# A change to a kernel

A Trainium2 kernel in raw Bass. Each change is traced through the code before it is run; then its result is given, and at the end why.

## The kernel

This version passes the check below. Parts that the changes do not touch are left out, as marked.

~~~python
from contextlib import ExitStack
import math
import numpy as np
import concourse.bass as bass
from concourse import mybir
ALU = mybir.AluOpType
ACT = mybir.ActivationFunctionType
AX = mybir.AxisListType
F32 = mybir.dt.float32
F32R = mybir.dt.float32r
BF16 = mybir.dt.bfloat16
I32 = mybir.dt.int32
U8 = mybir.dt.uint8
P = 128
S = 64
B2 = 2
H = 16
DH = P // H
RING = 4
EPS = 1e-5
MASKED = -(2.0 ** 100)
def wait(eng, sem, n, last=None):
    if isinstance(n, int):
        if last is not None:
            n = min(n, last)
        if n <= 0:
            return
    eng.wait_ge(sem, n)
def run_steps(eng, count, depth, ring, step):
    head = depth + ring
    assert depth % ring == 0 and (count - head) % ring == 0 and count >= head
    for i in range(head):
        step(i, i % ring)
    if count > head:
        with eng.Fori(0, (count - head) // ring) as turn:
            for r in range(ring):
                step(turn * ring + (head + r), r)
    for i in range(count, count + depth):
        step(i, i % ring)
def rel_bucket(rp, buckets=32, max_distance=128):
    nb = buckets // 2
    out = (rp > 0).astype(np.int32) * nb
    rp = np.abs(rp)
    exact = nb // 2
    large = exact + (np.log(np.maximum(rp, 1).astype(np.float32) / np.float32(exact))
                     / np.float32(math.log(max_distance / exact)) * np.float32(nb - exact)).astype(np.int32)
    return out + np.where(rp < exact, rp, np.minimum(large, nb - 1))
class Core:
    pass
def allocate(c, nc, ctx, NT):
    c.nc, c.NT = nc, NT
    c.sb = lambda name, shape, dt=F32: ctx.enter_context(nc.sbuf_tensor(name, shape, dt))
    c.x = c.sb("x_all", [P, NT, P])
    c.stats = c.sb("ln_stats", [P, NT, 6])
    c.rstd = c.sb("ln_rstd", [P, NT])
    c.nmr = c.sb("ln_neg_mean_rstd", [P, NT])
    c.ln_tmp = c.sb("ln_tmp", [P, 3, NT])
    c.ident = c.sb("ident", [P, P])
    c.ident_bf = c.sb("ident_bf", [P, P], BF16)
    c.head_of_row = c.sb("head_of_row", [P, 4])
    c.ones_row = c.sb("ones_row", [1, P])
# ... lines 62 to 68 left out
            def made_next(instruction):
                nonlocal n
                n += 1
                instruction.then_inc(made, 1)
                pool.wait_ge(made, n)
# ... lines 74 to 91 left out
        def _(sp):
            for dst, src in parts[:half]:
                sp.dma_start(dst, src).then_inc(s_sp, 16)
            sp.wait_ge(s_sp, 16 * half)
        @block.scalar
        def _(act):
            for dst, src in parts[half:]:
                act.dma_start(dst, src).then_inc(s_act, 16)
            if parts[half:]:
                act.wait_ge(s_act, 16 * (len(parts) - half))
def load_x(c, x_dram, sems):
    NT = c.NT
    CH = 8
# ... lines 105 to 109 left out
        def _(sp):
            for q in range(NT // CH):
                sp.dma_start(c.x[:, q * CH:(q + 1) * CH, :],
                             x_dram[q * CH * P:(q + 1) * CH * P, :].rearrange("(t p) d -> p t d", p=P)
                             ).then_inc(landed[q], 16)
        @block.vector
        def _(dve):
            for q in range(NT // CH):
                dve.wait_ge(landed[q], 16)
                for t in range(q * CH, (q + 1) * CH):
                    dve.bn_stats(c.stats[:, t, :], c.x[:, t, :]).then_inc(stats_made, 1)
            dve.wait_ge(stats_made, NT)
# ... lines 122 to 147 left out
        def _(act):
            act.wait_ge(var_made, 1)
            act.activation(diff, var, ACT.Sqrt).then_inc(root_made, 1)
def attention(c, name, sems, w, linear=False, mask=None, key_mask=False, rel=None, scale=1.0,
# ... lines 152 to 154 left out
    DEPTH = 8
    NE = 4 if moe else 1
    masked = mask is not None
    with ExitStack() as ctx:
        sb = lambda n, shape, dt=F32: ctx.enter_context(nc.sbuf_tensor(f"{name}_{n}", shape, dt))
        pb = lambda n, shape: ctx.enter_context(nc.psum_tensor(f"{name}_{n}", shape, F32))
# ... lines 161 to 171 left out
        PT = sb("probs_T", [P, 2, 8, P])
# ... lines 173 to 199 left out
        def at(i, r, lag):
            u = i - lag
            if not isinstance(u, int) or 0 <= u < NT:
                yield u, (r - lag) % RING
        def turns(u, s, n):
            return (u - s) * (n // RING) + n
# ... lines 206 to 475 left out
def split_weights(c, name, parts, sems):
    nc = c.nc
    with ExitStack() as ctx:
        staged = [ctx.enter_context(nc.sbuf_tensor(f"{name}_staged{i}", shape, F32))
# ... lines 480 to 485 left out
        def _(act):
            for t, (shape, _, hi, lo) in zip(staged, parts):
                act.activation(hi, t[tuple(slice(None) for _ in shape)], ACT.Copy).then_inc(hi_made, 1)
        @block.vector
        def _(dve):
            for i, (t, (shape, _, hi, lo)) in enumerate(zip(staged, parts)):
                dve.wait_ge(hi_made, i + 1)
                dve.tensor_tensor(lo, t[tuple(slice(None) for _ in shape)], hi, ALU.subtract).then_inc(lo_made, 1)
            dve.wait_ge(lo_made, len(parts))
def products(pe, out, whi, wlo, xhi, xlo, first=True, last=True):
    pe.matmul(out, whi, xlo, start=first, stop=False, skip_group_check=True)
    pe.matmul(out, wlo, xhi, start=False, stop=False, skip_group_check=True)
    return pe.matmul(out, whi, xhi, start=False, stop=last, skip_group_check=True)
GT = 4
N4 = GT * P
class Front:
    def __init__(self, c, name, ctx, sems):
        nc = c.nc
        self.c = c
        self.xhat = ctx.enter_context(nc.sbuf_tensor(name + "_xhat", [P, 2, GT, P], F32))
        self.xh = ctx.enter_context(nc.sbuf_tensor(name + "_xh", [P, 2, N4], F32R))
        self.xl = ctx.enter_context(nc.sbuf_tensor(name + "_xl", [P, 2, N4], F32R))
        self.psT = ctx.enter_context(nc.psum_tensor(name + "_psT", [P, N4], F32))
        self.xhat_made, self.xT_done = sems(name + "_xhat_made"), sems(name + "_xT_done")
        self.hi_made, self.lo_made = sems(name + "_xh_made"), sems(name + "_xl_made")
    def vector_norm(self, dve, u, s):
        wait(dve, self.xT_done, u - 1)
        for k in range(GT):
            t = u * GT + k
            last = dve.tensor_scalar(self.xhat[:, s, k, :], self.c.x[:, t, :], self.c.rstd[:, bass.ds(t, 1)],
                                     self.c.nmr[:, bass.ds(t, 1)], ALU.mult, ALU.add)
        last.then_inc(self.xhat_made, 1)
    def tensor_transpose(self, pe, u, s):
        wait(pe, self.xhat_made, u + 1)
        wait(pe, self.lo_made, u)
        for k in range(GT):
            last = pe.transpose(self.psT[:, P * k:P * k + P], self.xhat[:, s, k, :], self.c.ident[:, :])
        last.then_inc(self.xT_done, 1)
    def scalar_hi(self, act, u, s):
        wait(act, self.xT_done, u + 1)
        act.activation(self.xh[:, s, :], self.psT[:, :], ACT.Copy).then_inc(self.hi_made, 1)
    def vector_lo(self, dve, u, s):
        wait(dve, self.hi_made, u + 1)
        dve.tensor_tensor(self.xl[:, s, :], self.psT[:, :], self.xh[:, s, :], ALU.subtract).then_inc(self.lo_made, 1)
def steps_of(NG):
    def at(i, r, lag):
        u = i - lag
        if not isinstance(u, int) or 0 <= u < NG:
            yield u, (r - lag) % 2
    return at
def gate_logits(c, name, sems, gate, bias, E):
    nc, NG = c.nc, c.NT // GT
    with ExitStack() as ctx:
        f = Front(c, name, ctx, sems)
        lT = ctx.enter_context(nc.sbuf_tensor(name + "_logitsT", [P, 2, N4], F32))
        psL = ctx.enter_context(nc.psum_tensor(name + "_psL", [P, N4], F32))
        psG = ctx.enter_context(nc.psum_tensor(name + "_psG", [P, N4], F32))
        l_done, l_kept = sems(name + "_l_done"), sems(name + "_l_kept")
        g_done, g_kept, cleared = sems(name + "_g_done"), sems(name + "_g_kept"), sems(name + "_cleared")
        block = ctx.enter_context(nc.Block())
        at = steps_of(NG)
        @block.vector
        def _(dve):
            def step(i, r):
                for u, s in at(i, r, 3):
                    wait(dve, g_done, u + 1)
                    dve.tensor_copy(c.logits[:, bass.ds(u * GT, GT), 0:E],
                                    psG[:, :].rearrange("p (t e) -> p t e", e=P)[:, :, 0:E]).then_inc(g_kept, 1)
                for u, s in at(i, r, 0):
                    f.vector_norm(dve, u, s)
                for u, s in at(i, r, 1):
                    wait(dve, l_done, u - 1)
                    f.vector_lo(dve, u, s)
            run_steps(dve, NG, 4, 2, step)
            dve.wait_ge(g_kept, NG)
        @block.gpsimd
        def _(pool):
            pool.memset(lT[:, :, :], 0.0).then_inc(cleared, 1)
        @block.scalar
        def _(act):
            act.wait_ge(cleared, 1)
            def step(i, r):
                for u, s in at(i, r, 1):
                    wait(act, l_done, u - 1)
                    f.scalar_hi(act, u, s)
                for u, s in at(i, r, 2):
                    wait(act, l_done, u + 1)
                    wait(act, g_done, u - 1)
                    act.activation(lT[0:E, s, :], psL[0:E, :], ACT.Identity, bias=bias).then_inc(l_kept, 1)
            run_steps(act, NG, 4, 2, step)
        @block.tensor
        def _(pe):
            def step(i, r):
                for u, s in at(i, r, 1):
                    f.tensor_transpose(pe, u, s)
                for u, s in at(i, r, 2):
                    wait(pe, f.lo_made, u + 1)
                    wait(pe, l_kept, u)
                    products(pe, psL[0:E, :], gate[0], gate[1], f.xh[:, s, :], f.xl[:, s, :]).then_inc(l_done, 1)
                for u, s in at(i, r, 3):
                    wait(pe, l_kept, u + 1)
                    wait(pe, g_kept, u)
                    for k in range(GT):
                        last = pe.transpose(psG[:, P * k:P * k + P], lT[:, s, P * k:P * k + P], c.ident[:, :])
                    last.then_inc(g_done, 1)
            run_steps(pe, NG, 4, 2, step)
def chain(eng, sem):
    n = 0
    def run(instruction):
        nonlocal n
        n += 1
        instruction.then_inc(sem, 1)
        eng.wait_ge(sem, n)
    return run
def soft_moe(c, name, sems, ew_hi, ew_lo, eb_blocks, E=8, THRESHOLD=0.1, HALF=4):
    nc, NT, NG = c.nc, c.NT, c.NT // GT
    with ExitStack() as ctx:
        block = ctx.enter_context(nc.Block())
        red = ctx.enter_context(nc.sbuf_tensor(name + "_red", [P, NT], F32))
        less, ex, step = sems(name + "_less"), sems(name + "_exp"), sems(name + "_gates")
        L = c.logits[:, :, 0:E]
        R = red[:, :].unsqueeze(2).broadcast_to([P, NT, E])
        @block.vector
        def _(dve):
            run = chain(dve, step)
            run(dve.tensor_reduce(red[:, :], L, AX.X, ALU.max))
            dve.tensor_tensor(L, L, R, ALU.subtract).then_inc(less, 1)
            dve.wait_ge(ex, 1)
            run(dve.tensor_reduce(red[:, :], L, AX.X, ALU.add))
            run(dve.reciprocal(red[:, :], red[:, :]))
            run(dve.tensor_tensor(L, L, R, ALU.mult))
            run(dve.scalar_tensor_tensor(out=L, in0=L, scalar=THRESHOLD, in1=L, op0=ALU.is_ge, op1=ALU.mult))
            run(dve.tensor_reduce(red[:, :], L, AX.X, ALU.add))
            run(dve.scalar_tensor_tensor(out=red[:, :], in0=red[:, :], scalar=0.0, in1=red[:, :],
                                         op0=ALU.is_equal, op1=ALU.add))
            run(dve.reciprocal(red[:, :], red[:, :]))
            run(dve.tensor_tensor(L, L, R, ALU.mult))
        @block.scalar
        def _(act):
            act.wait_ge(less, 1)
            act.activation(L, L, ACT.Exp).then_inc(ex, 1)
    with ExitStack() as ctx:
        f = Front(c, name, ctx, sems)
        wq = ctx.enter_context(nc.sbuf_tensor(name + "_w4", [P, 2, GT * E], F32))
        wT = ctx.enter_context(nc.sbuf_tensor(name + "_w4T", [GT * E, 2, P], F32))
        psE = ctx.enter_context(nc.psum_tensor(name + "_psE", [P, 2, E * P], F32))
        psW = ctx.enter_context(nc.psum_tensor(name + "_psW", [P, N4], F32))
        psB = ctx.enter_context(nc.psum_tensor(name + "_psB", [P, N4], F32))
        wq_made, wT_done, wT_kept = sems(name + "_w4_made"), sems(name + "_w4T_done"), sems(name + "_w4T_kept")
        bias_done, bias_summed = sems(name + "_bias_done"), sems(name + "_bias_summed")
        parts = ctx.enter_context(nc.sbuf_tensor(name + "_parts", [P, 2, HALF, P], F32))
        e_done, summed, stats_made = sems(name + "_e_done"), sems(name + "_summed"), sems(name + "_stats")
        added0 = sems(name + "_added0")
        parts_made, folded, parts_summed = sems(name + "_parts_made"), sems(name + "_folded"), sems(name + "_psummed")
        block = ctx.enter_context(nc.Block())
        at = steps_of(NG)
        SUMS = E - HALF
        @block.tensor
        def _(pe):
            def step(i, r):
                for k in range(GT):
                    for u, s in at(i, r, 1):
                        if k == 0:
                            wait(pe, wT_kept, u + 1)
                            wait(pe, bias_summed, u)
                            pe.matmul(psB[:, :], wT[:, s, :], eb_blocks, start=True, stop=True
                                      ).then_inc(bias_done, 1)
                            wait(pe, f.lo_made, u + 1)
                        t = u * GT + k
                        tok = slice(P * k, P * k + P)
                        wait(pe, summed, (t - 1) * SUMS)
                        wait(pe, parts_made, t - 1)
                        for half in (1, 0):
                            cols = slice(512 * half, 512 * half + 512)
                            out = psE[:, k % 2, cols]
                            pe.matmul(out, f.xl[:, s, tok], ew_hi[:, cols], start=True, stop=False,
                                      skip_group_check=True)
                            pe.matmul(out, f.xh[:, s, tok], ew_lo[:, cols], start=False, stop=False,
                                      skip_group_check=True)
                            mm = pe.matmul(out, f.xh[:, s, tok], ew_hi[:, cols], start=False, stop=True,
                                           skip_group_check=True)
                            mm.then_inc(e_done, 1)
                    if k == 1:
                        for u, s in at(i, r, 0):
                            f.tensor_transpose(pe, u, s)
                            wait(pe, wq_made, u + 1)
                            wait(pe, wT_kept, u)
                            pe.transpose(psW[0:GT * E, 0:P], wq[:, s, :], c.ident[:, :]).then_inc(wT_done, 1)
            run_steps(pe, NG, 2, 2, step)
        @block.scalar
        def _(act):
            def step(i, r):
                for k in range(GT):
                    for u, s in at(i, r, 1):
                        t = u * GT + k
                        wait(act, e_done, 2 * t + 1)
                        wait(act, parts_summed, t - 1)
                        for j in range(HALF):
                            e = SUMS + j
                            last = act.activation(parts[:, k % 2, j, :], psE[:, k % 2, P * e:P * e + P], ACT.Copy,
                                                  scale=c.logits[:, t, e:e + 1])
                        last.then_inc(parts_made, 1)
                    if k == 1:
                        for u, s in at(i, r, 0):
                            wait(act, e_done, 2 * (u - 1) * GT)
                            f.scalar_hi(act, u, s)
                            wait(act, wT_done, u + 1)
                            wait(act, bias_done, u - 1)
                            act.activation(wT[:, s, :], psW[0:GT * E, 0:P], ACT.Copy).then_inc(wT_kept, 1)
            run_steps(act, NG, 2, 2, step)
        @block.gpsimd
        def _(pool):
            def step(i, r):
                for k in range(GT):
                    for u, s in at(i, r, 1):
                        t = u * GT + k
                        wait(pool, parts_made, t + 1)
                        pool.tensor_tensor(parts[:, k % 2, 0:2, :], parts[:, k % 2, 0:2, :],
                                           parts[:, k % 2, 2:4, :], ALU.add).then_inc(folded, 1)
                        wait(pool, folded, t + 1)
                        wait(pool, summed, (t + 1) * SUMS)
                        pool.tensor_tensor(c.x[:, t, :], c.x[:, t, :], parts[:, k % 2, 0, :], ALU.add
                                           ).then_inc(added0, 1)
                        wait(pool, added0, t + 1)
                        pool.tensor_tensor(c.x[:, t, :], c.x[:, t, :], parts[:, k % 2, 1, :], ALU.add
                                           ).then_inc(parts_summed, 1)
            run_steps(pool, NG, 2, 2, step)
        @block.vector
        def _(dve):
            def step(i, r):
                for k in range(GT):
                    for u, s in at(i, r, 1):
                        if k == 0:
                            wait(dve, bias_done, u + 1)
                            dve.tensor_tensor(c.x[:, bass.ds(u * GT, GT), :],
                                              psB[:, :].rearrange("p (t d) -> p t d", d=P),
                                              c.x[:, bass.ds(u * GT, GT), :], ALU.add).then_inc(bias_summed, 1)
                            wait(dve, bias_summed, u + 1)
                        t = u * GT + k
                        wait(dve, e_done, 2 * t + 2)
                        for e in range(SUMS):
                            if e:
                                wait(dve, summed, t * SUMS + e)
                            dve.scalar_tensor_tensor(out=c.x[:, t, :], in0=psE[:, k % 2, P * e:P * e + P],
                                                     scalar=c.logits[:, t, e:e + 1], in1=c.x[:, t, :],
                                                     op0=ALU.mult, op1=ALU.add).then_inc(summed, 1)
                    for u, s in at(i, r, 2):
                        t = u * GT + k
                        wait(dve, parts_summed, t + 1)
                        dve.bn_stats(c.stats[:, t, :], c.x[:, t, :]).then_inc(stats_made, 1)
                    for u, s in at(i, r, 0):
                        if k == 0:
                            f.vector_norm(dve, u, s)
                            wait(dve, wT_done, u - 1)
                            dve.tensor_copy(wq[:, s, :].rearrange("p (t e) -> p t e", e=E),
                                            c.logits[:, bass.ds(u * GT, GT), 0:E]).then_inc(wq_made, 1)
                        if k == 2:
                            wait(dve, e_done, 2 * (u - 1) * GT)
                            f.vector_lo(dve, u, s)
            run_steps(dve, NG, 2, 2, step)
            dve.wait_ge(stats_made, NT)
def routed_relu(c, name, sems, gd, w1, b1, w2, out_bias, HC=4):
    nc, NT, NG = c.nc, c.NT, c.NT // GT
    UNITS = 3 * HC
    with ExitStack() as ctx:
        f = Front(c, name, ctx, sems)
        sb = lambda n, shape, dt=F32: ctx.enter_context(nc.sbuf_tensor(f"{name}_{n}", shape, dt))
        pb = lambda n, shape: ctx.enter_context(nc.psum_tensor(f"{name}_{n}", shape, F32))
        sem = lambda n: sems(f"{name}_{n}")
        eh, el = sb("eh", [P, 2, 2, N4], F32R), sb("el", [P, 2, 2, N4], F32R)
        h = sb("h", [P, 2, N4])
        hh, hl = sb("hh", [P, 2, N4], F32R), sb("hl", [P, 2, N4], F32R)
        ysb = sb("y", [P, 2, N4])
        psD, psH, psY, psO = pb("D", [P, N4]), pb("H", [P, 2, N4]), pb("Y", [P, 2, N4]), pb("O", [P, N4])
        d_done, masked = sem("d_done"), sem("masked")
        h_done, h_kept, hh_made, hl_made = sem("h_done"), sem("h_kept"), sem("hh_made"), sem("hl_made")
        used, y_done, y_kept, o_done = sem("used"), sem("y_done"), sem("y_kept"), sem("o_done")
        based, summed, stats_made, split0 = sem("based"), sem("summed"), sem("stats"), sem("split0")
        block = ctx.enter_context(nc.Block())
        at = steps_of(NG)
        @block.tensor
        def _(pe):
            def second(u, s, q):
                n = u * UNITS + q
                wait(pe, hl_made, n + 1)
                if q == 0:
                    wait(pe, y_kept, u - 1)
                mm = products(pe, psY[:, s, :], w2[0][:, q, :], w2[1][:, q, :], hh[:, q % 2, :], hl[:, q % 2, :],
                              first=q == 0, last=q == UNITS - 1)
                mm.then_inc(used, 1)
            def step(i, r):
                for q in range(UNITS):
                    for u, s in at(i, r, 1):
                        n = u * UNITS + q
                        if q == 0:
                            wait(pe, split0, u + 1)
                        wait(pe, h_kept, n - 1)
                        e = q // HC
                        xh, xl = (f.xh[:, s, :], f.xl[:, s, :]) if e == 2 else (eh[:, s, e, :], el[:, s, e, :])
                        products(pe, psH[:, q % 2, :], w1[0][:, q * P:q * P + P], w1[1][:, q * P:q * P + P],
                                 xh, xl).then_inc(h_done, 1)
                        if q >= 2:
                            second(u, s, q - 2)
                    for u, s in at(i, r, 2):
                        if q < 2:
                            second(u, s, q + UNITS - 2)
                        if q == 3:
                            wait(pe, y_kept, u + 1)
                            wait(pe, summed, u * GT)
                            for k in range(GT):
                                mm = pe.transpose(psO[:, P * k:P * k + P], ysb[:, s, P * k:P * k + P],
                                                  c.ident[:, :])
                            mm.then_inc(o_done, 1)
                    for u, s in at(i, r, 0):
                        if q == 5:
                            f.tensor_transpose(pe, u, s)
                        if q == 8:
                            wait(pe, f.lo_made, u + 1)
                            wait(pe, masked, 2 * u)
                            products(pe, psD[:, :], gd[0], gd[1], f.xh[:, s, :], f.xl[:, s, :]).then_inc(d_done, 1)
            run_steps(pe, NG, 2, 2, step)
        @block.scalar
        def _(act):
            def step(i, r):
                for q in range(UNITS):
                    for u, s in at(i, r, 1):
                        n = u * UNITS + q
                        wait(act, h_done, n + 1)
                        wait(act, hh_made, n - 1)
                        wait(act, hl_made, n - 1)
                        act.activation(h[:, q % 2, :], psH[:, q % 2, :], ACT.Relu, bias=b1[:, q:q + 1]
                                       ).then_inc(h_kept, 1)
                    for u, s in at(i, r, 2):
                        if q == 1:
                            wait(act, used, u * UNITS + UNITS)
                            wait(act, o_done, u - 1)
                            act.activation(ysb[:, s, :], psY[:, s, :], ACT.Copy).then_inc(y_kept, 1)
                    for u, s in at(i, r, 0):
                        if q == 5:
                            wait(act, h_done, (u - 1) * UNITS)
                            f.scalar_hi(act, u, s)
            run_steps(act, NG, 2, 2, step)
        @block.gpsimd
        def _(pool):
            def step(i, r):
                for q in range(UNITS):
                    for u, s in at(i, r, 1):
                        n = u * UNITS + q
                        wait(pool, hh_made, n + 1)
                        wait(pool, used, n - 1)
                        pool.tensor_tensor(hl[:, q % 2, :], h[:, q % 2, :], hh[:, q % 2, :], ALU.subtract
                                           ).then_inc(hl_made, 1)
                    for u, s in at(i, r, 0):
                        if q == 10:
                            wait(pool, masked, 2 * u + 2)
                            pool.tensor_tensor(eh[:, s, 0, :], f.xh[:, s, :], eh[:, s, 1, :], ALU.subtract)
                            pool.tensor_tensor(el[:, s, 0, :], f.xl[:, s, :], el[:, s, 1, :], ALU.subtract
                                               ).then_inc(split0, 1)
            run_steps(pool, NG, 2, 2, step)
        @block.vector
        def _(dve):
            def step(i, r):
                for q in range(UNITS):
                    for u, s in at(i, r, 1):
                        n = u * UNITS + q
                        wait(dve, h_kept, n + 1)
                        wait(dve, used, n - 1)
                        dve.tensor_copy(hh[:, q % 2, :], h[:, q % 2, :]).then_inc(hh_made, 1)
                    for u, s in at(i, r, 2):
# ... lines 855 to 858 left out
                        if q == 4:
                            wait(dve, based, u + 1)
                            wait(dve, o_done, u + 1)
                            for k in range(GT):
                                t = u * GT + k
                                dve.tensor_tensor(c.x[:, t, :], psO[:, P * k:P * k + P], c.x[:, t, :], ALU.add
                                                  ).then_inc(summed, 1)
                        if q == 5:
                            for k in range(GT):
                                t = u * GT + k
                                wait(dve, summed, t + 1)
                                dve.bn_stats(c.stats[:, t, :], c.x[:, t, :]).then_inc(stats_made, 1)
                    for u, s in at(i, r, 0):
# ... lines 872 to 885 left out
def routed_swiglu(c, name, sems, w1, w3, w2, I, E=7):
    nc, NT, NG = c.nc, c.NT, c.NT // GT
    chunks = [(o, min(P, I - o)) for o in range(0, I, P)]
    IC = len(chunks)
    UNITS = (E + 1) * IC
    with ExitStack() as octx:
        onehot = octx.enter_context(nc.sbuf_tensor(name + "_onehot", [P, NT, E], BF16))
        w_routed = octx.enter_context(nc.sbuf_tensor(name + "_w_routed", [P, NT], F32))
        w_shared = octx.enter_context(nc.sbuf_tensor(name + "_w_shared", [P, NT], F32))
        with ExitStack() as ctx:
            red = ctx.enter_context(nc.sbuf_tensor(name + "_red", [P, NT], F32))
            first = ctx.enter_context(nc.sbuf_tensor(name + "_first", [P, E], F32))
            block = ctx.enter_context(nc.Block())
            clipped, sig, step = sems(name + "_clipped"), sems(name + "_sigmoid"), sems(name + "_route")
            L = c.logits[:, :, 0:E]
            R = red[:, :].unsqueeze(2).broadcast_to([P, NT, E])
# ... lines 902 to 920 left out
            def _(act):
                act.wait_ge(clipped, 1)
                act.activation(L, L, ACT.Sigmoid).then_inc(sig, 1)
        ctx = octx
        f = Front(c, name, ctx, sems)
        sb = lambda n, shape, dt=F32: ctx.enter_context(nc.sbuf_tensor(f"{name}_{n}", shape, dt))
        pb = lambda n, shape: ctx.enter_context(nc.psum_tensor(f"{name}_{n}", shape, F32))
# ... lines 928 to 938 left out
        used, y_kept, o_done = sem("used"), sem("y_kept"), sem("o_done")
        summed, stats_made = sem("summed"), sem("stats")
        block = ctx.enter_context(nc.Block())
        at = steps_of(NG)
        ROUTED = E * IC
        @block.tensor
        def _(pe):
            def masks(u, s, e):
                wait(pe, hot_made, u + 1)
                wait(pe, masked, 2 * (u * E + e))
                for k in range(GT):
                    mm = pe.matmul(psM[:, P * k:P * k + P],
                                   hot[:, s, k * E + e:k * E + e + 1].broadcast_to([P, P]), c.ident_bf[:, :],
                                   start=k == 0, stop=True, skip_group_check=True)
                mm.then_inc(m_done, 1)
            def second(u, q):
                n = u * UNITS + q
                k = chunks[q % IC][1]
                wait(pe, hl_made, n + 1)
                shared = int(q >= ROUTED)
                if q in (0, ROUTED):
                    wait(pe, y_kept, 2 * u - 1 + shared)
                products(pe, psY[:, shared, :], w2[0][0:k, q, :], w2[1][0:k, q, :], hh[0:k, q % 2, :],
                         hl[0:k, q % 2, :], first=q in (0, ROUTED), last=q in (ROUTED - 1, UNITS - 1)
                         ).then_inc(used, 1)
            def transpose_back(u, which):
                wait(pe, y_kept, 2 * u + 1 + which)
                wait(pe, summed, (2 * u + which) * GT)
                wait(pe, f.lo_made, u + 2, NG)
                for k in range(GT):
                    mm = pe.transpose(f.psT[:, P * k:P * k + P], ysb[:, which, P * k:P * k + P], c.ident[:, :])
                mm.then_inc(o_done, 1)
            def step(i, r):
                for q in range(UNITS):
# ... lines 973 to 998 left out
                    for u, s in at(i, r, 0):
                        if q == 9:
                            wait(pe, summed, 2 * GT * (u - 1))
                            f.tensor_transpose(pe, u, s)
            run_steps(pe, NG, 2, 2, step)
        @block.scalar
        def _(act):
            def keep_y(u, which):
                wait(act, used, u * UNITS + (ROUTED, UNITS)[which])
                wait(act, o_done, 2 * u - 1 + which)
                act.activation(ysb[:, which, :], psY[:, which, :], ACT.Copy).then_inc(y_kept, 1)
# ... lines 1010 to 1031 left out
        def _(pool):
            def step(i, r):
                for u, s in at(i, r, 1):
                    for q in range(UNITS):
                        n = u * UNITS + q
                        k = chunks[q % IC][1]
                        wait(pool, hh_made, n + 1)
                        wait(pool, used, n - 1)
                        pool.tensor_tensor(hl[0:k, q % 2, :], h[0:k, q % 2, :], hh[0:k, q % 2, :], ALU.subtract
                                           ).then_inc(hl_made, 1)
            run_steps(pool, NG, 2, 2, step)
        @block.vector
        def _(dve):
            def add_y(u, which):
                wait(dve, o_done, 2 * u + 1 + which)
                w = (w_routed, w_shared)[which]
                if which:
                    wait(dve, summed, (2 * u + 1) * GT)
                for k in range(GT):
                    t = u * GT + k
                    dve.scalar_tensor_tensor(out=c.x[:, t, :], in0=f.psT[:, P * k:P * k + P],
                                             scalar=w[:, bass.ds(t, 1)], in1=c.x[:, t, :],
                                             op0=ALU.mult, op1=ALU.add).then_inc(summed, 1)
            def step(i, r):
                def mask(u, s, e):
                    wait(dve, m_done, u * E + e + 1)
                    wait(dve, a_done, u * UNITS + (e - 1) * IC if e >= 2 else (u - 1) * UNITS + ROUTED)
                    for dst, src in ((eh, f.xh), (el, f.xl)):
                        dve.tensor_tensor(dst[:, e % 2, :], psM[:, :], src[:, s, :], ALU.mult).then_inc(masked, 1)
                for q in range(UNITS):
# ... lines 1062 to 1075 left out
                    for u, s in at(i, r, 2):
                        if q == 4:
                            add_y(u, 0)
                        if q == 7:
                            add_y(u, 1)
                            for k in range(GT):
                                t = u * GT + k
                                wait(dve, summed, (2 * u + 1) * GT + k + 1)
                                dve.bn_stats(c.stats[:, t, :], c.x[:, t, :]).then_inc(stats_made, 1)
                    for u, s in at(i, r, 0):
# ... lines 1086 to 1095 left out
def relative_bias(c, name, sems, rel_dram, scratch, rel):
    nc = c.nc
    buckets = rel_bucket(np.arange(2 * S - 1) - (S - 1))
    with ExitStack() as ctx:
        table = ctx.enter_context(nc.sbuf_tensor(name + "_table", [H, 32], F32))
        line = ctx.enter_context(nc.sbuf_tensor(name + "_line", [H, 2 * S], F32))
        bias = ctx.enter_context(nc.sbuf_tensor(name + "_bias", [P, H, S], F32))
        flip = ctx.enter_context(nc.sbuf_tensor(name + "_flip", [P, P], F32))
# ... lines 1104 to 1107 left out
        def _(sp):
            sp.dma_start(table[:, :], rel_dram).then_inc(loaded, 16)
            sp.wait_ge(lined, 2 * S)
            sp.dma_start(scratch, line[:, :]).then_inc(written, 16)
            sp.wait_ge(written, 16)
            for b in range(B2):
                sp.dma_start(bias[S * b:S * b + S, :, :], bass.AP(scratch.tensor, 0, [[1, S], [2 * S, H], [1, S]])
                             ).then_inc(spread, 16)
        @block.gpsimd
        def _(pool):
            run = chain(pool, flipped)
            run(pool.memset(flip[:, :], 0.0))
            for total in (S - 1, S - 1 + P):
                run(pool.affine_select(out=flip[:, :], in_=flip[:, :], compare_op=ALU.not_equal, fill=1.0,
                                       base=-total, pattern=[[1, P]], channel_multiplier=1))
            run(pool.tensor_copy(rel["flip"][:, :], flip[:, :]))
        @block.vector
        def _(dve):
            dve.wait_ge(loaded, 16)
            for j, bucket in enumerate(list(buckets) + [0]):
                dve.tensor_copy(line[:, j:j + 1], table[:, int(bucket):int(bucket) + 1]).then_inc(lined, 1)
            dve.wait_ge(spread, 32)
            dve.tensor_copy(rel["hi"][:, :, :], bias[:, :, :]).then_inc(split, 1)
            dve.wait_ge(split, 1)
            dve.tensor_tensor(rel["lo"][:, :, :], bias[:, :, :], rel["hi"][:, :, :], ALU.subtract).then_inc(split, 1)
            dve.wait_ge(split, 2)
def context_attention(c, name, sems, ctx_dram, ctxT, mask, gamma, beta, scale):
    nc, NT = c.nc, c.NT
    DEPTH = 4
    with ExitStack() as octx:
        o_all = octx.enter_context(nc.sbuf_tensor(name + "_o_all", [P, NT, P], F32))
        with ExitStack() as ctx:
            sb = lambda n, shape, dt=F32: ctx.enter_context(nc.sbuf_tensor(f"{name}_{n}", shape, dt))
            pb = lambda n, shape: ctx.enter_context(nc.psum_tensor(f"{name}_{n}", shape, F32))
# ... lines 1142 to 1158 left out
            def at(i, r, lag):
                u = i - lag
                if not isinstance(u, int) or 0 <= u < NT:
                    yield u, (r - lag) % RING
            def turns(u, s):
                return (u - s) * 4 + 16
            @block.sync
            def _(sp):
                def step(i, r):
                    for u, s in at(i, r, 0):
                        rows = bass.ds(u * P, P)
                        wait(sp, s_done, u - 3)
                        sp.dma_start(kT[:, s, :], ctxT[:, rows]).then_inc(k_loaded[s], 16)
                        wait(sp, mb_made, u - 3)
                        sp.dma_start(m_raw[:, s, :], mask[rows, :]).then_inc(m_loaded[s], 16)
                        wait(sp, o_done, u - 3)
                        sp.dma_start(v[:, s, :], ctx_dram[rows, :]).then_inc(v_loaded[s], 16)
                run_steps(sp, NT, DEPTH, RING, step)
            @block.gpsimd
            def _(pool):
                pool.memset(pr[:, :, :], 0.0).then_inc(zeroed, 1)
# ... lines 1180 to 1260 left out
        with ExitStack() as ctx:
            normed, scaled, summed = sems(name + "_normed"), sems(name + "_scaled"), sems(name + "_summed")
            based, stats2 = sems(name + "_based"), sems(name + "_stats2")
            block = ctx.enter_context(nc.Block())
            @block.scalar
            def _(act):
                with act.Fori(0, NT) as t:
                    act.activation(o_all[:, t, :], o_all[:, t, :], ACT.Identity, bias=c.nmr[:, bass.ds(t, 1)],
                                   scale=c.rstd[:, bass.ds(t, 1)]).then_inc(normed, 1)
            @block.gpsimd
            def _(pool):
                with pool.Fori(0, NT // GT) as u:
                    o4 = o_all[:, bass.ds(u * GT, GT), :]
                    x4 = c.x[:, bass.ds(u * GT, GT), :]
                    pool.tensor_tensor(x4, x4, beta.unsqueeze(1).broadcast_to([P, GT, P]), ALU.add)
                    pool.wait_ge(normed, (u + 1) * GT)
                    pool.tensor_tensor(o4, o4, gamma.unsqueeze(1).broadcast_to([P, GT, P]), ALU.mult
                                       ).then_inc(scaled, 1)
            @block.vector
            def _(dve):
                with dve.Fori(0, NT // GT) as u:
                    o4 = o_all[:, bass.ds(u * GT, GT), :]
                    x4 = c.x[:, bass.ds(u * GT, GT), :]
                    dve.wait_ge(scaled, u + 1)
                    dve.tensor_tensor(x4, x4, o4, ALU.add).then_inc(summed, 1)
                    dve.wait_ge(summed, u + 1)
                    for k in range(GT):
                        dve.bn_stats(c.stats[:, u * GT + k, :], c.x[:, u * GT + k, :]).then_inc(stats2, 1)
                dve.wait_ge(stats2, NT)
def mixture_gates(c, name, sems, wg1, bg1, wg2, bg2, bias_w, scratch, moe, scale, E=4, TOP_K=2):
    nc, NT = c.nc, c.NT
    NB = B2 * NT
    with ExitStack() as ctx:
        sb = lambda n, shape, dt=F32: ctx.enter_context(nc.sbuf_tensor(f"{name}_{n}", shape, dt))
        pb = lambda n, shape: ctx.enter_context(nc.psum_tensor(f"{name}_{n}", shape, F32))
# ... lines 1296 to 1310 left out
        def _(pool):
            run = chain(pool, const)
            for b in range(B2):
                for half in range(B2):
                    run(pool.memset(mean_of[S * half:S * half + S, b:b + 1], 1.0 / S if half == b else 0.0))
            for e in range(E):
                for j in range(E):
                    run(pool.memset(earlier[:, e, j:j + 1], 1.0 if j < e else 0.0))
# ... lines 1319 to 1322 left out
            def step(u, s):
                wait(dve, pooled_done, (u - 1) * GT)
                for k in range(GT):
                    t = u * GT + k
                    last = dve.tensor_scalar(xhat[:, s, k, :], c.x[:, t, :], c.rstd[:, bass.ds(t, 1)],
                                             c.nmr[:, bass.ds(t, 1)], ALU.mult, ALU.add)
                last.then_inc(xhat_made, 1)
# ... lines 1330 to 1356 left out
            def step(u, s):
                wait(pe, xhat_made, u + 1)
                for k in range(GT):
                    t = u * GT + k
                    pe.matmul(psP[:, bass.ds(t * B2, B2)], xhat[:, s, k, :], mean_of[:, :], start=True,
                              stop=True, skip_group_check=True).then_inc(pooled_done, 1)
# ... lines 1363 to 1375 left out
        def _(act):
            act.wait_ge(pooled_done, NT)
            act.activation(pooled[:, :], psP[:, 0:NB], ACT.Copy).then_inc(act_done, 1)
            act.wait_ge(pe_done, 1)
            act.activation(hidden[:, :], psH[:, 0:NB], ACT.Relu, bias=bg1).then_inc(act_done, 1)
            act.wait_ge(exp_in, 1)
            act.activation(lg[:, :], lg[:, :], ACT.Exp).then_inc(act_done, 1)
        @block.sync
        def _(sp):
            sp.wait_ge(w_made, 1)
            sp.dma_start(scratch[0:NB, :], w[:, :]).then_inc(written, 16)
            sp.wait_ge(written, 16)
            for b in range(B2):
                sp.dma_start(moe["w_tok"][S * b:S * b + S, :, :],
                             bass.AP(scratch.tensor, b * E, [[0, S], [B2 * E, NT], [1, E]])).then_inc(spread, 16)
            sp.wait_ge(spread, 16 * B2)
def store_x(c, out, sems):
    NT = c.NT
    with ExitStack() as ctx:
        block = ctx.enter_context(c.nc.Block())
        stored = sems("x_stored")
        @block.sync
        def _(sp):
            CH = 8
            for q in range(NT // CH):
                sp.dma_start(out[q * CH * P:(q + 1) * CH * P, :].rearrange("(t p) d -> p t d", p=P),
                             c.x[:, q * CH:(q + 1) * CH, :]).then_inc(stored, 16)
            sp.wait_ge(stored, 16 * (NT // CH))
def column(v):
    return v.rearrange("(p o) -> p o", o=1)
def everywhere(v):
    return v.rearrange("(o n) -> o n", o=1).broadcast_to([P, v.shape[0]])
def row(v):
    return v.rearrange("(o n) -> o n", o=1)
def program(nc, a, out, NT, stages):
    with ExitStack() as outer:
        c = Core()
        in_use = []
        def sems(name):
            in_use.append(nc.alloc_semaphore(name=name))
            return in_use[-1]
        def free_semaphores():
            nc.all_engine_barrier()
            nc.clear_and_free_semaphores(in_use)
            nc.all_engine_barrier()
            in_use.clear()
# ... lines 1422 to 1424 left out
        SC = DH ** -0.5
        def stage(name):
            ctx = ExitStack()
            parts = []
            def sb(n, shape, dt=F32):
                return ctx.enter_context(nc.sbuf_tensor(f"{name}_w_{n}", shape, dt))
            def take(n, shape, src, dt=F32):
                t = sb(n, shape, dt)
                parts.append((t[tuple(slice(None) for _ in shape)], src))
                return t
            return ctx, sb, take, parts
        def scaled(name, dst, src):
            with ExitStack() as ctx:
                block = ctx.enter_context(nc.Block())
                done = sems(name + "_bias_scaled")
                @block.vector
                def _(dve):
                    dve.tensor_scalar(dst, src, SC, None, ALU.mult).then_inc(done, 1)
                    dve.wait_ge(done, 1)
        def projections(take, fmt):
            w = {n: take(n, [P, 1, P], a[fmt.format(n)].rearrange("k (o n) -> k o n", o=1)) for n in "qkv"}
            w["o"] = take("o", [P, P], a[fmt.format("o")])
            return w
# ... lines 1448 to 1460 left out
        if "L0f" in stages:
            free_semaphores()
            ctx, sb, take, parts = stage("L0f")
            with ctx:
                E = 8
# ... lines 1466 to 1474 left out
                    def _(pool):
                        pool.memset(eb[:, :, :], 0.0).then_inc(cleared, 1)
                        pool.wait_ge(cleared, 1)
# ... lines 1478 to 1488 left out
        if "L1a" in stages:
            free_semaphores()
            ctx, sb, take, parts = stage("L1a")
            with ctx:
# ... lines 1493 to 1496 left out
                relative_bias(c, "L1a_rel", sems, a["L1_xattn_rel_bias"],
                              nc.dram_tensor("rel_scratch", [H, 2 * S], F32, kind="Internal").ap(), rel)
                layernorm_scales(c, "L1a", sems)
                attention(c, "L1a", sems, w, mask=a["mask1"], key_mask=True, rel=rel, ctxT=a["ctx_T"])
        if "L1f" in stages:
            free_semaphores()
            ctx, sb, take, parts = stage("L1f")
            with ctx:
                HID = a["L1_ffn_w1"].shape[2]
                HC = HID // P
                U = 3 * HC
# ... lines 1508 to 1518 left out
                with ExitStack() as pctx:
                    gd = pctx.enter_context(nc.sbuf_tensor("L1f_gd", [P, 1], F32))
# ... lines 1521 to 1523 left out
                    def _(dve):
                        run = chain(dve, done)
                        run(dve.tensor_tensor(ob[0][:, :], ob[0][:, :], ob[1][:, :], ALU.add))
                        run(dve.tensor_tensor(ob[0][:, :], ob[0][:, :], ob[2][:, :], ALU.add))
                        run(dve.tensor_tensor(gd[:, :], g[:, 1:2], g[:, 0:1], ALU.subtract))
                        run(dve.tensor_copy(gdh[:, :], gd[:, 0:1].broadcast_to([P, P])))
                        run(dve.tensor_tensor(gdl[:, :], gd[:, 0:1].broadcast_to([P, P]), gdh[:, :], ALU.subtract))
# ... lines 1531 to 1556 left out
        if "L2f" in stages:
            free_semaphores()
            ctx, sb, take, parts = stage("L2f")
            with ctx:
                E, C, I = a["L2_ffn_ew1"].shape
                IC = -(-I // P)
# ... lines 1563 to 1600 left out
        if "L3f" in stages:
            free_semaphores()
            ctx, sb, take, parts = stage("L3f")
            with ctx:
                E = 4
# ... lines 1606 to 1619 left out
                mixture_gates(c, "L3f_gate", sems, wg1[:, :], bg1[:, :], wg2[:, :], bg2[0:B2 * NT, :], bias_w,
                              nc.dram_tensor("gate_scratch", [P, E], F32, kind="Internal").ap(), moe, SC)
                attention(c, "L3f", sems, w, moe=moe, scale=SC, out_bias=bo[:, :])
        store_x(c, out, sems)
def layout(inp):
    T = np.ascontiguousarray
# ... lines 1626 to 1642 left out
def kernel(**inputs):
    import concourse.bacc as bacc
    from concourse.bass_utils import run_bass_kernel_spmd
    nc = bacc.Bacc("TRN2", target_bir_lowering=False, num_devices=1)
    arrays = layout({n: np.asarray(v) for n, v in inputs.items()})
    tokens = arrays["x"].shape[0]
    a = {n: nc.dram_tensor(n, v.shape, mybir.dt.from_np(v.dtype), kind="ExternalInput").ap()
         for n, v in arrays.items()}
    out = nc.dram_tensor("out", [tokens, P], F32, kind="ExternalOutput").ap()
    program(nc, a, out, tokens // P, ("L0a", "L0f", "L1a", "L1f", "L2a", "L2f", "L3a", "L3f"))
    result = run_bass_kernel_spmd(nc, [arrays], core_ids=[0])
    return result.results[0]["out"].reshape(np.asarray(inputs["x"]).shape)
~~~

## The check

Each version is built for the chip and then run in the instruction-level simulator with its race detector on. The run must end, and the outputs must be finite and agree with the reference within bounds. A version can fail by a data race, a semaphore race, a deadlock, NaN or inf, wrong values, a read of memory that it has not written, or a refusal by the build. The simulator fills memory that was never written with NaN and refuses most reads of bytes that still belong to an earlier tile. The race detector takes semaphore waits and drains, with what follows from them, as order. Queue order serves between TensorE's matmuls and transposes, except in the row-tile case below; on another engine it does not order a compute instruction's write after an earlier compute instruction's read, whatever the distance. It also counts as data races, when nothing orders them, two engines on one PSUM bank and 32-partition quadrant, reads included; two matmuls from different row tiles of one tiling mode into one bank and quadrant; and two Pool instructions in which different Q7 cores both read or both write the same 16 partitions, the cores being counted from each operand's start partition. A wait on an engine's compute instruction covers its earlier compute instructions. Most reads of SBUF or PSUM bytes last written under another tensor's name are refused, padding included.

## Change 1, to the kernel above

~~~diff
--- before.py
+++ after.py
@@ -634,8 +634,9 @@
         wq_made, wT_done, wT_kept = sems(name + "_w4_made"), sems(name + "_w4T_done"), sems(name + "_w4T_kept")
         bias_done, bias_summed = sems(name + "_bias_done"), sems(name + "_bias_summed")
         parts = ctx.enter_context(nc.sbuf_tensor(name + "_parts", [P, 2, HALF, P], F32))
+        total = ctx.enter_context(nc.sbuf_tensor(name + "_total", [P, 2, GT, P], F32))
         e_done, summed, stats_made = sems(name + "_e_done"), sems(name + "_summed"), sems(name + "_stats")
-        added0 = sems(name + "_added0")
+        added = sems(name + "_added")
         parts_made, folded, parts_summed = sems(name + "_parts_made"), sems(name + "_folded"), sems(name + "_psummed")
         block = ctx.enter_context(nc.Block())
         at = steps_of(NG)
@@ -702,12 +703,9 @@
                         wait(pool, parts_made, t + 1)
                         pool.tensor_tensor(parts[:, k % 2, 0:2, :], parts[:, k % 2, 0:2, :],
                                            parts[:, k % 2, 2:4, :], ALU.add).then_inc(folded, 1)
+                        wait(pool, added, u - 1)
                         wait(pool, folded, t + 1)
-                        wait(pool, summed, (t + 1) * SUMS)
-                        pool.tensor_tensor(c.x[:, t, :], c.x[:, t, :], parts[:, k % 2, 0, :], ALU.add
-                                           ).then_inc(added0, 1)
-                        wait(pool, added0, t + 1)
-                        pool.tensor_tensor(c.x[:, t, :], c.x[:, t, :], parts[:, k % 2, 1, :], ALU.add
+                        pool.tensor_tensor(total[:, s, k, :], parts[:, k % 2, 0, :], parts[:, k % 2, 1, :], ALU.add
                                            ).then_inc(parts_summed, 1)
             run_steps(pool, NG, 2, 2, step)
         @block.vector
@@ -731,7 +729,11 @@
                                                      op0=ALU.mult, op1=ALU.add).then_inc(summed, 1)
                     for u, s in at(i, r, 2):
                         t = u * GT + k
-                        wait(dve, parts_summed, t + 1)
+                        if k == 0:
+                            wait(dve, parts_summed, (u + 1) * GT)
+                            x4 = c.x[:, bass.ds(u * GT, GT), :]
+                            dve.tensor_tensor(x4, x4, total[:, s], ALU.add).then_inc(added, 1)
+                            wait(dve, added, u + 1)
                         dve.bn_stats(c.stats[:, t, :], c.x[:, t, :]).then_inc(stats_made, 1)
                     for u, s in at(i, r, 0):
                         if k == 0:
~~~

### Trace

1. Hunks in order.
 - Allocations: a new SBUF tensor `total`, `[P, 2, GT, P]` F32, is added in the second part of `soft_moe`. Semaphore `added0` is replaced by `added`.
 - Pool body: `wait(pool, summed, (t + 1) * SUMS)`, both in-place adds into `c.x`, and the `added0` increment and wait go. `wait(pool, added, u - 1)` arrives, with one add of `parts[:, k % 2, 0, :]` and `parts[:, k % 2, 1, :]` into `total[:, s, k, :]`, which increments `parts_summed`.
 - Vector body at lag 2: the wait per tile on `parts_summed` becomes, at `k == 0`, a wait for `(u + 1) * GT`, one add of `total[:, s]` into `x4` (four tiles), an increment of `added`, and a wait for `added` at `u + 1`.

2. Space and shapes. `total` takes 2*4*128*4 = 4096 bytes per partition. NT is not printed, so no sum can be formed. `total[:, s]` drops one dimension and leaves `[P, 4, 128]`, the shape of `x4`. Every operand of the new Pool and Vector adds is F32 in SBUF at partition 0, and no PSUM reaches Pool. These are legal.

3. Does the slot of `total` agree on both sides? Pool handles group u at step i = u+1 with s = (r-1)%2. Vector handles it at i = u+2 with s = (r-2)%2. With r = i%2, both give u%2. Group 0 is written in slot 0 at step 1 and read from slot 0 at step 2; group 5 uses slot 1 both times. All four k are written before `parts_summed` reaches 4(u+1), so the Vector read is of written bytes, under their own name.

4. Can Pool overwrite a slot still being read? Group u reuses the slot of u-2. `wait(pool, added, u - 1)` at u = 2 asks for 1, the increment of group 0's add; at u = 5 it asks for 4, that of group 3. For u = 0 and 1 the helper skips the wait or meets n <= 0 and returns, and the slots are fresh. The wait closes this.

5. Does the `parts` ring survive? Scalar writes slot k%2 for tile t after `parts_summed` >= t-1, which covers tile t-2. The increment now sits on the only add that reads `parts[..., 0]` and `parts[..., 1]`, and the fold before it is awaited through `folded` = t+1. Closed.

6. Is there a cycle? Vector at step i, k = 0, needs `parts_summed` = 4(i-1), so Pool has finished group i-2. Pool's group i-2 needs `added` = i-3, that is group i-4, added at Vector step i-2. That group's Scalar work needs `e_done` for tiles through 4(i-2)+3, and PE for those needs `summed` only through two tiles back, issued by Vector at step i-1. PE's `wT_kept` and `lo_made` for group i-2 were met at earlier steps. All point backward, so no deadlock appears.

7. The removed `summed` wait. Formerly, Pool's final increment for tile t came after `summed` reached 4(t+1), so Vector's wait on `parts_summed` also covered its own last accumulation into `c.x[:, t, :]`. Now Pool touches neither `c.x` nor `summed`. Which wait puts Vector's accumulations before the new read of `x4`?

8. First trip. Tile 3 (group 0) is accumulated at step 1, k = 3, by four `scalar_tensor_tensor` instructions; the last increments `summed` to 16. Step 2, k = 0, first runs lag 1 for group 1: it waits for `bias_summed` at 2, a later Vector instruction, and then for `summed` at 17, 18 and 19. These cover the instruction that gave 16. Group 0's `x4` add follows. Ordered.

9. Middle trip. For group u at step u+2, lag 1 handles group u+1 ahead of lag 2 in the same k = 0 pass. `wait(dve, bias_summed, u + 2)` and `wait(dve, summed, 16(u+1) + 1)` cover the earlier writes. Ordered.

10. Last trip, u = NG-1, at i = NG+1, in the closing loop `range(count, count + depth)` with depth 2. At lag 1 `at` would give u = NG, which is not below NG, so nothing is yielded. The step begins with lag 2: `wait(dve, parts_summed, (u + 1) * GT)`, that is NT, and then the `x4` add reads tiles NT-4 to NT-1.
 The last write to tile NT-1 is the e = 3 accumulation at step NG, k = 3. Before it Vector waits for `summed` = 4(NT-1)+3, which covers e = 2. The e = 3 increment makes 4*NT.

11. Does any wait reach 4*NT before that read? After e = 3, step NG issues only the `bn_stats` of tile NT-5; its `stats_made` is awaited after `run_steps`. Lag 0 yields nothing. Through `parts_summed` = NT: Pool waits for `parts_made` and `folded`; Scalar waits for `e_done`; PE's greatest `summed` wait is `(t - 1) * SUMS` = 4(NT-2). `added` from group NG-3 or earlier precedes the write. None covers e = 3.

12. Does the queue order it? The Trainium skill's VectorE page states that the pipeline drain does not make a same-engine read-after-write safe, and that a semaphore is needed. It notes that one intervening Vector instruction removed the stale reads it measured. A `bn_stats` does intervene, but the check takes only waits and drains as order, so the write of `c.x[:, NT-1, :]` and its read and rewrite by `x4` stay unordered.

13. Remaining places. `bn_stats` follows `wait(dve, added, u + 1)`, so its read of x is ordered. `added` is incremented by Vector alone and its waits are thresholds. PE's reuse of `psE` keeps its own `summed` and `parts_made` waits.

14. Weighing. The slots, counts and shapes close. The finding of steps 10 to 12 is on every schedule, in the final group, because the removed `summed` wait was the only thing ordering the last accumulation before Vector's next access to that tile. The forecast is a data race on `c.x`.

Verdict before the run: it fails with a data race (chance of passing: 7 in 100).

### Result

The version failed with a data race.

~~~text
RaceCondition: Single-core race (core 0)
READ(x_all) without proper synchronization with prior op WRITE(x_all) which is DVE instruction #1271, but this READ is only synchronized with DVE instructions through #1270.
Prior Instruction I-4918 : DVE TensorScalarPtr wait:S[L0f_summed]>=255 out=[dt.float32@x_all_set+8064:[[8192, 128], [1, 128]]] in=[dt.float32@L0f_psE_set+1408:[[2048, 128], [1, 128]], dt.float32@L0f_w_logits_set+507:[[512, 128], [1, 1]], dt.float32@x_all_set+8064:[[8192, 128], [1, 128]]] op0=AluOpType.mult reverse0=False op1=AluOpType.add reverse1=False apply_transpose=False is_tensor_scalar_addr=False is_scalar_tensor_tensor=True is_tensor_tensor_scan=False negate_second_output=False  update:S[L0f_summed]++1
Current Instruction I-4921 : DVE TensorTensor wait:S[L0f_psummed]>=64 out=[dt.float32@x_all_set+7680:[[8192, 128], [1, 512]]] in=[dt.float32@x_all_set+7680:[[8192, 128], [1, 512]], dt.float32@L0f_total_set+512:[[1024, 128], [1, 512]]] op=AluOpType.add  update:S[L0f_added]++1
~~~

## Trying a fix

Step 10 found it. I-4918's wait `L0f_summed` >= 255 is 4*63+3, so it is the e = 3 write of tile 63, at column 8064. I-4921 reads columns from 7680, awaiting only `L0f_psummed` >= 64. Before it, Vector must await `summed` at `(u + 1) * GT * SUMS`.

~~~diff
--- before.py
+++ after.py
@@ -732,4 +732,5 @@
                         if k == 0:
                             wait(dve, parts_summed, (u + 1) * GT)
+                            wait(dve, summed, (u + 1) * GT * SUMS)
                             x4 = c.x[:, bass.ds(u * GT, GT), :]
                             dve.tensor_tensor(x4, x4, total[:, s], ALU.add).then_inc(added, 1)
~~~

In the last group the new wait asks for 256, which the e = 3 write of tile 63 supplies, so the `x4` add follows every accumulation. In earlier groups lag 1 has already awaited higher counts. Vector issued all the counted increments in earlier steps, so no cycle arises, and no memory or semaphore is added. The remaining risk is a second race hidden behind the first; the `total` slots, `parts` ring and `added` counts appear closed. Chance of passing: 93 in 100.

The patched version passed the check.

The run confirms that the missing wait on `summed` was the fault in the simulator; the patched version was not run on a chip. The patch cures it with real order and keeps `total` and the single add per group. It gives up only the freedom to start the last group's add before its final accumulation completes. A wait for `(t + 1) * SUMS` after the e loop would also serve.

## Why change 1 failed

The deciding rule is the check's: on Vector, waits and drains alone count as order. Before the change the Pool line `wait(pool, summed, (t + 1) * SUMS)` tied each tile's last Vector accumulation to `parts_summed`, so a wait on Pool also covered Vector's own writes.

On a chip, one intervening Vector instruction removed the stale reads measured on the VectorE page. The `bn_stats` of tile 59 intervenes, and the add also waits for Pool, so harm is unclear (not run).

The trace in hindsight. Steps 10 to 12 decided it, and they hold.

Step 5 calls the new Pool add "the only add that reads `parts[..., 0]` and `parts[..., 1]`". The fold is an add too and reads `parts[:, k % 2, 0:2, :]`. The conclusion stands, since the fold comes earlier and is awaited through `folded`.

The pass of the patched version settles the slot and deadlock questions of steps 4 and 6 in the simulator only.

To carry over. When an engine no longer touches a buffer and its wait on a second engine is removed, check whether that wait also ordered the second engine's own writes before its later accesses, and trace the closing steps, where work at smaller lags and its waits no longer run.
